# A change to a kernel

A Trainium2 kernel in raw Bass. Each change is traced through the code before it is run; then its result is given, and at the end why.

## The inputs

From the reference program:

~~~python
kernel_name = 'mk_adj_resnorm_d4_adj_256_a24c0c'
~~~

The reference program's inputs, by name, type and shape:

~~~text
x: float32 [4096, 256]
adj: int32 [4096, 4096]
L0_gnn_W: float32 [4, 256, 64]
L0_gnn_a: float32 [4, 128, 1]
L1_gnn_W: float32 [256, 256]
L1_gnn_a1: float32 [64]
L1_gnn_a2: float32 [64]
L2_gnn_W: float32 [256, 256]
L2_gnn_a_src: float32 [256, 1]
L2_gnn_a_dst: float32 [256, 1]
L2_gnn_W_bcdt: float32 [256, 384]
L2_gnn_b_bcdt: float32 [384]
L2_gnn_abp_w: float32 [128, 256]
L2_gnn_abp_b: float32 [256]
L2_gnn_cp_w: float32 [128, 1]
L2_gnn_cp_b: float32 [1]
L2_gnn_W_hz: float32 [256, 1024]
L2_gnn_b_hz: float32 [1024]
L2_gnn_out_w: float32 [512, 256]
L2_gnn_out_b: float32 [256]
L2_gnn_fe1_w: float32 [256, 512]
L2_gnn_fe1_b: float32 [512]
L2_gnn_fe_ln_g: float32 [512]
L2_gnn_fe_ln_b: float32 [512]
L2_gnn_fe2_w: float32 [512, 256]
L2_gnn_fe2_b: float32 [256]
L2_gnn_A: float32 [128]
L2_gnn_D: float32 [1]
L2_gnn_g1_w: float32 [512, 512]
L2_gnn_g1_b: float32 [512]
L2_gnn_g_ln_g: float32 [512]
L2_gnn_g_ln_b: float32 [512]
L2_gnn_g2_w: float32 [512, 256]
L2_gnn_g2_b: float32 [256]
L2_gnn_ln_g: float32 [256]
L2_gnn_ln_b: float32 [256]
L3_gnn_W: float32 [256, 256]
L3_gnn_b: float32 [256]
L3_gnn_a: float32 [256, 1]
~~~

## The kernel

This version passes the check below. Parts that the changes do not touch are left out, as marked.

~~~python
from contextlib import ExitStack
import concourse.bass as bass
from concourse import mybir
ds = bass.ds
ALU = mybir.AluOpType
ACT = mybir.ActivationFunctionType
AX = mybir.AxisListType
RMAX = bass.bass_isa.ReduceOp.max
F32 = mybir.dt.float32
BF16 = mybir.dt.bfloat16
FP8 = mybir.dt.float8e4
U8 = mybir.dt.uint8
U32 = mybir.dt.uint32
I32 = mybir.dt.int32
P = 128
N = 4096
F = 256
T = N // P
QT = 4
QUADS = T // QT
H = 4
D = F // H
# ... lines 23 to 25 left out
GT = 4
GI = GT * P
NG = N // GI
BITS = 8
Q = T // BITS
WORDS = GI // 4
ONE = 0x40404040
BIG = 2.0 ** 60
SLOPES = (0.01, 0.2, 0.2)
EPS = 1e-5
# ... lines 36 to 42 stand in the diff
EI = ET * P
EG = T // ET
# ... lines 45 to 58 stand in the diff
def first_values_before(l):
    return sum(2 * FIRST_CHUNKS for m in TURN if m < l)
B2 = 1.0 - SLOPES[2]
DOWN = 2.0 ** -30
# ... lines 63 to 75 left out
class Chain:
    def __init__(self, sem):
        self.sem, self.start, self.local, self.base = sem, 0, 0, 0
    def enter(self, i, per):
        self.base, self.per, self.local = self.start + i * per, per, 0
    def settle(self):
        self.start += self.local
        self.base, self.local = self.start, 0
# ... lines 84 to 87 left out
    def next(self):
        self.local += 1
        return self.base + self.local
def gnn_kernel(nc, A, out, last_layer=3):
    with ExitStack() as ctx:
        def sb(name, shape, dt=F32):
            return ctx.enter_context(nc.sbuf_tensor(name, shape, dt))
        def sem(name):
            return ctx.enter_context(nc.semaphore(name))
# ... lines 97 to 107 left out
        srow = sb("srow", [P, 2, GI])
        arena = sb("arena", [P, T * F])
        weights = sb("weights", [P, 2, F + 2 * H])
        avec = sb("avec", [P, 2, F])
        bvec = sb("bvec", [P, F])
        scores = sb("scores", [P, 2 * H, T])
        kscores = sb("kscores", [P, H, T])
        kpass = sb("kpass", [P, 2, T])
        emul = sb("emul", [P, 2, H, T])
        cmul = sb("cmul", [P, 2, H, T])
        zrow = sb("zrow", [P, 3, H, T])
        smax = sb("smax", [P, 2, H])
# ... lines 120 to 129 left out
        ident = sb("ident", [P, P])
# ... lines 131 to 140 left out
        class Room:
            def __init__(self, view):
                self.view, self.at = view, 0
            def take(self, *shape):
# ... lines 145 to 147 left out
                piece = self.view[:, self.at:self.at + n]
# ... lines 149 to 204 left out
        bank = [ctx.enter_context(nc.psum_tensor(f"bank{i}", [P, 512], F32)) for i in range(8)]
        ps_a, ps_b, ps_c, ps_d = (bank[i][:, :] for i in (5, 6, 7, 4))
        ps_o1 = [(ps_b, ps_c), (bank[0][:, :], bank[1][:, :])]
        ps_o3 = [(ps_a, ps_c), (bank[0][:, :], bank[1][:, :])]
        ps_o4 = [ps_a, bank[0][:, :]]
        ps_3T, ps_3h = [bank[2][:, :], bank[3][:, :]], [ps_d, ps_b]
        src_dram = [nc.dram_tensor(f"src_dram{l}", [H * T, P], F32)[:, :] for l in range(3)]
        s_x = sem("x_loaded")
        s_w = sem("weights_loaded")
        s_wfix = sem("weights_fixed")
        s_fold = sem("weights_times_a")
        s_adj = [sem("adj_loaded0"), sem("adj_loaded1")]
        s_adjbf = sem("adj_is_bf16")
        s_packmm = sem("pack_matmul")
# ... lines 219 to 221 left out
        s_dve = sem("dve_chain")
# ... lines 223 to 230 left out
        s_xt = sem("xt_made")
        s_hps = sem("h_in_psum")
        s_h = sem("h_made")
# ... lines 234 to 244 stand in the diff
        s_vbig, s_vcast, s_vrest = sem("values_multiplied"), sem("values_cast"), sem("values_rest")
        s_vals = sem("values_made")
        s_srow = [sem("srow_loaded0"), sem("srow_loaded1")]
        s_above = sem("above_made")
        s_sides = sem("sides_made")
        s_unit = sem("unit_multiplied")
# ... lines 251 to 256 left out
        E.weights, E.rows, E.last_row = sem("e_weights_loaded"), sem("e_rows_loaded"), sem("e_ln_b_loaded")
# ... lines 258 to 260 left out
        E.slice, E.bank, E.raw = sem("e_slice_multiplied"), sem("e_bank_done"), sem("e_bank_copied")
# ... lines 262 to 265 left out
        E.whT, E.top, E.exp, E.bdt, E.ba, E.baT, E.hsT = (sem("e_made_" + n) for n in (
# ... lines 267 to 277 left out
        SUMS = NG * H + 1
        @block.sync
        def _(sp):
# ... lines 281 to 295 stand in the diff
                    for s, name in enumerate(("L1_gnn_a1", "L1_gnn_a2")):
                        for hd in range(H):
                            load_vector(avec[:, s, hd * D:(hd + 1) * D], A[name])
                elif l == 2:
                    load_vector(avec[:, 0, :], A["L2_gnn_a_src"][:, 0])
                    load_vector(avec[:, 1, :], A["L2_gnn_a_dst"][:, 0])
                else:
                    load_vector(bvec[:, :], A["L3_gnn_b"])
            def load_adj(t):
                for half in range(2):
                    if t > 0:
                        sp.wait_ge(s_adjbf, t * 2 + (half - 1))
                    sp.dma_start(adj_in[:, half, :], A["adj"][ds(t * P, P), half * 2048:(half + 1) * 2048])\
                        .then_inc(s_adj[half], 16)
            def score_rows(l):
                sp.wait_ge(s_src, l + 1)
                sp.dma_start(src_dram[l], srcT[:, :]).then_inc(s_srcst, 16)
                sp.wait_ge(s_srcst, 16 * (l + 1))
                flat = src_dram[l].rearrange("a b -> (a b)")
                def load(slot, grp):
                    sp.dma_start(srow[:, slot, :], flat[ds(grp * GI, GI)].partition_broadcast(P))\
                        .then_inc(s_srow[slot], 16)
                def load_next(gg, slot):
                    sp.wait_ge(s_above, (gg * 2 + (l * H * NG + slot - 1)) * BITS)
                    load(slot, gg * 2 + slot)
                if l == 2:
                    load(0, 0)
                    load(1, 1)
                    for g in range(2, NG):
# ... lines 325 to 331 stand in the diff
                    for at in range(1, len(FRONT) - 1):
                        for t in packs_of(at - 1):
                            if t > PACKED_FIRST:
                                load_adj(t)
                        p, g = FRONT[at + 1]
                        sp.wait_ge(s_above, at * BITS)
                        load((at + 1) % 2, p * NG + g)
                    first = len(FRONT) // 2
                load_weights(l + 1)
                with sp.Fori(first, H * NG // 2) as gg:
                    for slot in range(2):
                        load_next(gg, slot)
            def e_matrices():
                sp.wait_ge(s_packed, T + CREDIT)
                bcdt = A["L2_gnn_W_bcdt"].rearrange("(k p) f -> p k f", p=P)
                sp.dma_start(m_bdtc[:, :, 0:SD], bcdt[:, :, 0:SD]).then_inc(E.weights, 16)
                sp.dma_start(m_bdtc[:, :, SD:2 * SD], bcdt[:, :, 2 * SD:3 * SD]).then_inc(E.weights, 16)
                for name, m in (("fe1_w", m_fe1), ("W_hz", m_hz), ("fe2_w", m_fe2), ("out_w", m_out),
                                ("g1_w", m_g1)):
                    sp.dma_start(m, A[f"L2_gnn_{name}"].rearrange("(k p) f -> p k f", p=P)).then_inc(E.weights, 16)
                sp.dma_start(m_abp, A["L2_gnn_abp_w"]).then_inc(E.weights, 16)
            def e_rows():
                sp.wait_ge(s_unit, (H + H - 1) * UNITS + CREDIT)
                sp.dma_start(m_g2, A["L2_gnn_g2_w"].rearrange("(k p) f -> p k f", p=P)).then_inc(E.weights, 16)
                sp.dma_start(w_c, A["L2_gnn_W_bcdt"].rearrange("(k p) f -> p k f", p=P)[:, :, SD:2 * SD])\
                    .then_inc(E.rows, 16)
                for dst, src in ((row_A, A["L2_gnn_A"]), (row_cp, A["L2_gnn_cp_w"][:, 0]),
                                 (row_bc, A["L2_gnn_b_bcdt"][SD:2 * SD]),
                                 (row["b_bdt"][:, 0:SD], A["L2_gnn_b_bcdt"][0:SD]),
                                 (row["b_bdt"][:, SD:], A["L2_gnn_b_bcdt"][2 * SD:]),
                                 (c_d, A["L2_gnn_D"]), (c_cp, A["L2_gnn_cp_b"]),
                                 *((row[n], A[f"L2_gnn_{n}"]) for n in ("fe1_b", "g1_b", "out_b", "fe2_b", "g2_b",
                                                                        "ln_g"))):
                    sp.dma_start(dst, src.partition_broadcast(P)).then_inc(E.rows, 16)
                for name, c in (("abp_b", c_abp), ("b_hz", c_hz), ("fe_ln_g", ln_full[:, 0:4]),
                                ("fe_ln_b", ln_full[:, 4:8]), ("g_ln_g", ln_full[:, 8:12]),
# ... lines 368 to 375 stand in the diff
                if l == 1:
                    e_matrices()
                if l < 2:
                    score_rows(l)
                if l == 2:
                    sp.wait_ge(s_h, T * 3 + 1)
                    load_weights(3)
                if l == 1:
                    e_rows()
                if l == 2:
                    sp.wait_ge(s_exps, 3)
                    sp.dma_start(row["ln_b"], A["L2_gnn_ln_b"].partition_broadcast(P)).then_inc(E.last_row, 16)
                    score_rows(2)
                    sp.wait_ge(E.uT, 4 * EG)
# ... lines 390 to 392 left out
            with sp.Fori(0, QUADS) as q:
                sp.wait_ge(s_xmade, q * QT + (T * NORMS[4] + QT))
                sp.dma_start(out[ds(q * (QT * P), QT * P), :].rearrange("(t p) f -> p t f", p=P),
                             x[:, ds(q * QT, QT), :]).then_inc(s_out, 16)
            sp.wait_ge(s_out, 16 * QUADS)
        loaded_weights = [16 * 10, 16 * 19, 16 * 22, 16 * 25]
        E_WEIGHTS, E_ROWS = 16 * 9, 16 * 20
        def value_parts(eng, chain, vtmp, l, kind, j0, n, p, slot):
            big, rest = vtmp[:, 0, 0:n, :], vtmp[:, 1, 0:n, :]
            factor, hd = (emul[:, kind, p:p + 1], p) if l < 3 else (emul[:, 0, 1:2], 2 * p + kind)
# ... lines 403 to 405 left out
            eng.tensor_tensor(big[:, :, 0:D], h[:, ds(j0, n), hd * D:(hd + 1) * D],
                              e.to_broadcast([P, n, D]), ALU.mult).then_inc(chain.sem, 1)
# ... lines 408 to 412 left out
            eng.tensor_tensor(rest, big, part[0], ALU.subtract).then_inc(chain.sem, 1)
# ... lines 414 to 420 left out
        def first_tiles(l, u):
            out = []
            for kind, vtmp in enumerate((vtmp_dve, vtmp_pool)):
                j = slice(u * CHUNK, (u + 1) * CHUNK)
                factor, hd = (emul[:, kind, 0:1, j], 0) if l < 3 else (emul[:, 0, 1:2, j], kind)
# ... lines 426 to 429 left out
        def _(pool):
# ... lines 431 to 445 left out
            def make_rstd(l, q, st=lnst):
                pool.wait_ge(s_var, q + (NORMS[l] * QUADS + 1))
                pool.nop(nofuse=True)
                pool.tensor_scalar(st[:, :, 8:9], st[:, :, 7:8], EPS, None, ALU.add).then_inc(s_pool, 1)
# ... lines 450 to 457 left out
            def global_max(l):
                n = H if l < 2 else 1
                pool.wait_ge(s_pmax, l + 1)
                pool.partition_all_reduce(smax[:, 1, 0:n], smax[:, 0, 0:n], P, RMAX).then_inc(s_max, 1)
            def quotient(l, p, g, par, at=None):
                at = p * NG + g if at is None else at
                pool.wait_ge(s_quot, at + (TURN[l] * H * NG + CREDIT))
                pool.wait_ge(s_sums, at + (TURN[l] * SUMS + 3))
                pool.nop(nofuse=True)
                width = F // PASSES[l]
                dst = h[:, ds(g * GT, GT), p * width:(p + 1) * width]
                if l < 3:
                    c = [cmul[:, s, p:p + 1, ds(g * GT, GT)].rearrange("p a n -> p n a")
                         .to_broadcast([P, GT, C]) for s in range(2)]
                    pool.tensor_tensor(quot[:, 0], sums[:, par, :, 0, :], c[0], ALU.mult)
                    pool.tensor_tensor(quot[:, 1], sums[:, par, :, 1, :], c[1], ALU.mult)\
                        .then_inc(s_pool, 1)
                    pool.wait_ge(s_pool, chain.next())
                    pool.nop(nofuse=True)
                    pool.tensor_tensor(quot[:, 2], quot[:, 0], quot[:, 1], ALU.add).then_inc(s_pool, 1)
                    pool.wait_ge(s_pool, chain.next())
                    pool.nop(nofuse=True)
                    total, inverse = quot[:, 2], quot[:, 0, :, 0:1]
                    pool.tensor_tensor(inverse, total[:, :, D:C], minus_one, ALU.pow)\
                        .then_inc(s_pool, 1)
                    pool.wait_ge(s_pool, chain.next())
                    pool.nop(nofuse=True)
                    done = pool.tensor_tensor(dst, total[:, :, 0:D], inverse.to_broadcast([P, GT, D]), ALU.mult)
                    done.then_inc(s_quot, 1)
                    return
                total = sums[:, par]
                least, inverse = (quot[:, i, :, 0:2].unsqueeze(3) for i in range(2))
                pool.tensor_scalar(least, total[:, :, :, D:C], 2e-38, None, ALU.max).then_inc(s_pool, 1)
                pool.wait_ge(s_pool, chain.next())
                pool.nop(nofuse=True)
                pool.tensor_tensor(quot[:, 1, :, 0:2], quot[:, 0, :, 0:2], minus_one.to_broadcast([P, GT, 2]), ALU.pow)\
                    .then_inc(s_pool, 1)
                pool.wait_ge(s_pool, chain.next())
                pool.nop(nofuse=True)
                pool.tensor_tensor(dst.rearrange("p t (k d) -> p t k d", k=2), total[:, :, :, 0:D],
                                   inverse.to_broadcast([P, GT, 2, D]), ALU.mult).then_inc(s_quot, 1)
            def values_of(l, p, g):
                for kind in range(2):
                    made = value_parts(pool, chain, vtmp_pool, l, kind, g * GT, GT, p, p % 2)
                made.then_inc(s_vals, 1)
            def front():
                values = {0: (0, 1, 2), 1: (3, 4, 5), 2: (6, 7)}
# ... lines 505 to 517 stand in the diff
                links = 3 if l < 3 else 2
                per_group = VALUE_LINKS * 2 + links
                pool.wait_ge(s_vfirst, first_values_before(l) + 2 * FIRST_CHUNKS)
                if l == 0:
                    front()
                for p in range(2 if l == 0 else 0, PASSES[l] - (l == 3)):
                    if p == PASSES[l] - 1:
# ... lines 525 to 530 left out
                        quotient(l, p, NG - 2, 0)
                        make_rstd(l + 1, 0, lnst2[:, 0])
                        quotient(l, p, NG - 1, 1)
                        chain.settle()
                        continue
                    pool.wait_ge(s_unit, p * UNITS + (CREDIT + TURN[l] * H * UNITS))
                    def next_values(g):
# ... lines 538 to 543 stand in the diff
                            chain.enter(g, per_group)
                            next_values(g + 1)
                            quotient(l, p, g, par)
                    chain.leave(NG - 2)
                    next_values(NG - 1)
                    quotient(l, p, NG - 2, 0)
                    quotient(l, p, NG - 1, 1)
# ... lines 551 to 565 left out
            def rstd(stats, waits, at, signal):
                pool.wait_ge(waits, at)
                pool.nop(nofuse=True)
                pool.tensor_scalar(stats[:, 8:9], stats[:, 7:8], EPS, None, ALU.add).then_inc(s_pool, 1)
# ... lines 570 to 572 left out
            def dense2():
# ... lines 574 to 578 left out
                def finish(j):
                    tile = o_diff[j // (EG - 1)]
                    for t in range(ET):
                        pool.wait_ge(E.f_norm, j * ET + t + 1)
                        pool.tensor_tensor(tile[:, t, :], tile[:, t, :], row["ln_g"], ALU.mult).then_inc(s_pool, 1)
                        pool.wait_ge(s_pool, chain.next())
                        pool.tensor_tensor(tile[:, t, :], tile[:, t, :], row["ln_b"], ALU.add).then_inc(s_pool, 1)
                        xt = x[:, j * ET + t, :]
                        pool.wait_ge(s_pool, chain.next())
                        pool.tensor_tensor(xt, xt, tile[:, t, :], ALU.add).then_inc(E.x, 1)
                def parts(j):
# ... lines 590 to 594 left out
                    pool.tensor_tensor(o_base[b], henh[:, j % 2], hs2[:, j % 2], ALU.add).then_inc(E.parts, 1)
                def fuse(j):
                    b = j // (EG - 1)
                    pool.wait_ge(E.gate, j + 1)
                    pool.tensor_scalar(o_gate[b], o_gate[b], 0.5, 0.5, ALU.mult, ALU.add).then_inc(s_pool, 1)
# ... lines 600 to 648 left out
        def _(act):
            def copy_quad_xT(l, q):
                for half in range(2):
                    act.wait_ge(s_xtps, q * 2 + (l * 2 * QUADS + half + 2))
                    act.activation(xT[:, 2 * half:2 * half + 2].rearrange("p t k n -> p (t k n)"), bank[half][:, :],
                                   ACT.Copy).then_inc(s_xt, 1)
            def copy_quad_h(l, q):
                for i in range(QT):
                    act.wait_ge(s_hps, q * QT + (l * T + i + 1))
                    act.activation(h[:, q * QT + i, :], bank[2 + i][:, 0:F], ACT.Copy)
                    act.activation(scores[:, :, q * QT + i], bank[2 + i][:, F:F + 2 * H], ACT.Copy).then_inc(s_h, 1)
            def elu_exp(q):
                act.wait_ge(s_quot, H * NG - NG + CREDIT + q + 1)
                if q >= 3:
                    act.wait_ge(s_eluadd, q - 2)
                act.activation(ex[q % 3], h[:, q * QT:(q + 1) * QT, :], ACT.Relu, scale=-1.0).then_inc(s_elulow, 1)
# ... lines 665 to 684 stand in the diff
                    act.activation(part[i], vtmp[:, i], ACT.Copy).then_inc(s_vcast, 1)
                    yield
            def group(l, p, gg, par, first=False, at=None):
                if at is None:
                    sides, rows = gg * (2 * BITS) + (p * UNITS + par * BITS), gg * 16 + p * (NG // 2) * 16
                else:
                    sides, rows = at * BITS, at // 2 * 16
                def above_of(k, qs):
                    if qs[0] == 0:
                        act.wait_ge(s_sides, sides + (l * H * UNITS + k - 1 + CREDIT))
                        if not first:
                            act.nop(nofuse=True)
                    for q in qs:
                        last = act.activation(above[:, k % 2, q, :], srow[:, par, :], ACT.Relu, scale=BIG,
                                              bias=kpass[:, p % 2, k * Q + q:k * Q + q + 1], saturate=False)
                    if qs[-1] == Q - 1:
                        last.then_inc(s_above, 1)
                def row_there():
                    act.wait_ge(s_srow[par], rows + (l * H * NG // 2 + 1) * 16)
                if not first:
                    row_there()
                    act.nop(nofuse=True)
                    for k in range(BITS):
                        above_of(k, range(Q))
                    return
                for k in range(0, BITS, 2):
# ... lines 711 to 716 stand in the diff
                    next(one)
                    if k > 0:
                        above_of(k + 1, (1,))
                    next(two)
                    next(two)
# ... lines 722 to 730 stand in the diff
            def attention(l):
                scores_of(l, 0)
                if l == 0:
                    scores_of(0, 1)
                    for at, (p, g) in enumerate(FRONT):
                        group(0, p, None, at % 2, first=(at == 0), at=at)
# ... lines 737 to 753 left out
            def row_exp(g):
                act.wait_ge(E.shifted, g + 1)
                act.activation(srow[:, g % 2, :], srow[:, g % 2, :], ACT.Exp, scale=B2 / 2).then_inc(E.rowexp, 1)
            def relu(m):
# ... lines 758 to 762 left out
                if m >= DEPTH:
                    act.wait_ge(E.slice, m - DEPTH + 1)
# ... lines 765 to 770 left out
            def copy_bank(g, it):
                if it < GT - 1:
                    act.wait_ge(E.bank, g * (GT - 1) + it + 1)
                else:
                    act.wait_ge(E.slice, (g + 1) * BITS * Q)
                if g >= 2:
                    act.wait_ge(E.parts, (g - 1) * 2)
                act.activation(attn[:, g % 2, it, :], bank[it][:, 0:VW], ACT.Copy).then_inc(E.raw, 1)
            def dense2():
# ... lines 780 to 789 left out
                def linear(half, ps, gain, shift, lin, tanh, made):
                    for b in (2 * half, 2 * half + 1):
                        src = ps[:, (b % 2) * EI:(b % 2 + 1) * EI]
# ... lines 793 to 834 left out
                for i in range(EG):
                    old, j, g = 2 <= i, i - 2, i // 2
                    for slot in range(SLOTS):
# ... lines 838 to 853 left out
                        if slot == 7:
                            act.wait_ge(E.n3, i + 1)
                            act.activation(baT, ps_d[:, 0:EI], ACT.Copy).then_inc(E.baT, 1)
# ... lines 857 to 904 left out
                gate_tanh(EG - 1)
                for r in range(4, EG):
                    copy_h(r)
# ... lines 908 to 913 stand in the diff
                if l == 1:
                    for q in range(3):
                        elu_exp(q)
                if l < 3:
                    for q in range(QUADS):
                        copy_quad_xT(l, q)
                        if l == 1 and q + 3 < QUADS:
# ... lines 921 to 933 left out
        def _(pe):
            def dense(l, q):
                for half in range(2):
                    for i in (2 * half, 2 * half + 1):
                        if l > 0:
                            pe.wait_ge(s_xmade, q * QT + (NORMS[l] * T + i + 1))
                        for k in range(2):
# ... lines 941 to 946 stand in the diff
                    pe.wait_ge(s_xt, q * 2 + (l * 2 * QUADS + i // 2 + 1))
                    for k in range(2):
                        last = pe.matmul(bank[2 + i][:, 0:width], xT[:, i, k, :], weights[:, k, 0:width],
                                         start=(k == 0), stop=(k == 1))
                    last.then_inc(s_hps, 1)
            def pack_half(t, half, b):
                pe.wait_ge(s_adjbf, t * 2 + half + 1)
                for k in range(half * (BITS // 2), (half + 1) * (BITS // 2)):
                    for q in range(Q):
                        j = k * Q + q - half * (T // 2)
                        last = pe.matmul(bank[b][:, q * P:(q + 1) * P], adj_bf[:, t % 2, half, j * P:(j + 1) * P],
                                         powers[:, k, :], start=(k == 0 and q == 0),
                                         stop=(k == BITS - 1 and q == Q - 1), skip_group_check=True)
                last.then_inc(s_packmm, 1)
            def pack(t):
                pe.wait_ge(s_packed, t + 1)
                for half in range(2):
# ... lines 964 to 969 stand in the diff
                for k in range(BITS):
                    if first and k % 2 == 0:
                        pe.wait_ge(s_vfirst, first_values_before(l) + k + 2)
                    pe.wait_ge(s_sides, at * BITS + (TURN[l] * H * UNITS + k + 1 + CREDIT))
                    pe.nop(nofuse=True)
                    for q in range(Q):
                        v = values[:, slot, k * Q + q, :]
# ... lines 977 to 988 left out
                    last.then_inc(s_unit, 1)
                    if 1 <= k <= 2 * len(packs):
                        n, half = divmod(k - 1, 2)
                        if half == 0:
                            if at == 0:
                                pe.wait_ge(s_src, 1)
                                pe.wait_ge(s_packed, PACKED_FIRST + CREDIT)
                            else:
                                pe.wait_ge(s_banksum, PACKS * (at - 1) + n + 1)
# ... lines 998 to 1011 left out
            def attention(l):
                if l == 0:
                    for at, (p, g) in enumerate(FRONT):
# ... lines 1015 to 1017 left out
                        if at > 0:
                            pe.wait_ge(s_packed, packed_before(at) + CREDIT)
# ... lines 1020 to 1022 left out
            def dense2():
# ... lines 1024 to 1037 left out
                def attend(m):
                    unit, q = divmod(m, Q)
                    g, k = divmod(unit, BITS)
                    if k == BITS - 1:
                        it = q
# ... lines 1043 to 1195 left out
                pe.wait_ge(s_wfix, 4)
# ... lines 1197 to 1209 left out
                g2_product(EG - 1)
                for r in range(4, EG):
                    product3(r)
# ... lines 1213 to 1232 stand in the diff
                dense2()
        @block.vector
        def _(dve):
            chain = Chain(s_dve)
            def fold_weights(l, n):
                k, side = divmod(n, 2)
                col = F + side * H
                dve.wait_ge(s_w, loaded_weights[l])
                if n > 0:
                    dve.wait_ge(s_fold, 7 * l + 2 * n)
                dve.tensor_tensor(prod, weights[:, k, 0:F], avec[:, side, :], ALU.mult).then_inc(s_fold, 1)
# ... lines 1244 to 1249 left out
                last.then_inc(s_fold if n < 3 else s_wfix, 1)
            def convert(t, half):
                dve.wait_ge(s_adj[half], (t + 1) * 16)
                if t >= 2:
                    dve.wait_ge(s_packmm, t * 2 + half - 3 + CREDIT)
                dve.tensor_scalar(adj_bf[:, t % 2, half, :], adj_in[:, half, :], 0, None, ALU.is_gt)\
                    .then_inc(s_adjbf, 1)
            def store_packed(t, b):
                dve.wait_ge(s_packmm, t * 2 + (2 + CREDIT))
                dve.tensor_copy(packed_bytes[:, :, t * P:(t + 1) * P],
                                bank[b][:, :].rearrange("p (q n) -> p q n", q=Q)).then_inc(s_packed, 1)
            def add_to_x(l, q):
                xq, hq = (m[:, q * QT:(q + 1) * QT, :] for m in (x, h))
                dve.wait_ge(s_quot, l * H * NG - NG + CREDIT + q + 1)
                if l == 1:
                    dve.wait_ge(s_eluexp, q + 1)
                    dve.scalar_tensor_tensor(out=ex[q % 3], in0=ex[q % 3], scalar=-1.0, in1=hq, op0=ALU.add,
                                             op1=ALU.max).then_inc(s_dve, 1)
                    dve.wait_ge(s_dve, chain.next())
                    dve.tensor_tensor(xq, xq, ex[q % 3], ALU.add).then_inc(s_eluadd, 1)
                    dve.wait_ge(s_eluadd, q + 1)
                else:
                    dve.tensor_tensor(xq, xq, hq, ALU.add).then_inc(s_dve, 1)
                    dve.wait_ge(s_dve, chain.next())
            def quad_stats(l, q):
# ... lines 1275 to 1277 left out
                last.then_inc(s_dve, 1)
                dve.wait_ge(s_dve, chain.next())
# ... lines 1280 to 1282 left out
            def normalize(l, q):
                st = lnst2[:, q % 2]
                dve.wait_ge(s_rstd, q + (NORMS[l] * QUADS + 1))
# ... lines 1286 to 1313 left out
            def constants2():
# ... lines 1315 to 1323 left out
                dve.wait_ge(E.weights, E_WEIGHTS)
                for k in range(2):
                    dve.tensor_reduce(m_bdtc[:, k, 2 * SD:2 * SD + 1], w_c[:, k, :], AX.X, ALU.add)
                dve.tensor_reduce(ecol[:, 30:31], row_bc, AX.X, ALU.add).then_inc(s_dve, 1)
                dve.wait_ge(s_dve, chain.next())
                dve.tensor_tensor(c_one, c_one, ecol[:, 30:31], ALU.add).then_inc(E.ready, 1)
            def stats2():
                dve.wait_ge(s_h, T * 3 + 1)
                dve.tensor_reduce(smax[:, 0, 0:1], scores[:, H:H + 1, :], AX.X, ALU.max).then_inc(s_pmax, 1)
# ... lines 1333 to 1336 left out
                dve.tensor_scalar(emul[:, 0, 0, :], scores[:, H, :], smax[:, 1, 0:1], None, ALU.subtract)\
                    .then_inc(s_shift, 1)
                shift_row(0)
                dve.wait_ge(s_exps, 3)
# ... lines 1341 to 1343 left out
            def shift_row(g):
                dve.wait_ge(s_srow[g % 2], (g // 2 + (H * NG + 1)) * 16)
# ... lines 1346 to 1348 left out
            def square_row(g):
                dve.wait_ge(E.rowexp, g + 1)
                dve.nop(nofuse=True)
                dve.scalar_tensor_tensor(out=srow[:, g % 2, :], in0=srow[:, g % 2, :], scalar=DOWN,
                                         in1=srow[:, g % 2, :], op0=ALU.mult, op1=ALU.mult).then_inc(E.row, 1)
# ... lines 1354 to 1358 left out
            def weigh(m):
# ... lines 1360 to 1363 left out
                dve.scalar_tensor_tensor(out=w2[:, m % DEPTH, :], in0=w2[:, m % DEPTH, :],
                                         scalar=c_pos[:, jt:jt + 1], in1=edge[:, unit % 2, q, :].bitcast(FP8),
                                         op0=ALU.add, op1=ALU.mult).then_inc(E.w, 1)
# ... lines 1367 to 1372 left out
            def stats(l):
                n = H if l < 3 else 1
                if l < 3:
                    dve.wait_ge(s_h, T * (l + 1) + 1)
                src, dst = scores[:, 0:H, :], scores[:, H:H + n, :] if l < 3 else scores3
                dve.tensor_reduce(smax[:, 0, 0:n], dst, AX.X, ALU.max).then_inc(s_pmax, 1)
# ... lines 1379 to 1384 stand in the diff
                    dve.wait_ge(s_dve, chain.next())
                    dve.wait_ge(s_exps, 4)
                    dve.tensor_tensor(emul[:, 0, 1, :], emul[:, 0, 0, :], zrow[:, 0, 0, :], ALU.mult)\
                        .then_inc(s_emul, 1)
# ... lines 1389 to 1406 stand in the diff
            def banks_ready(l, count):
                dve.wait_ge(s_unit, count * BITS + (TURN[l] * H * UNITS + CREDIT))
                dve.wait_ge(s_quot, count + (TURN[l] * H * NG + CREDIT - 2))
            def evacuate(l, half, slot, count):
                banks_ready(l, count)
                for it in range(GT):
                    last = sum_parts(l, half, slot, it)
                last.then_inc(s_sums, 1)
            LINKS = {0: 2 * BITS, 1: 2 * BITS, 3: 0}
            def output_norm(q, k):
                xq, hq = (m[:, ds(q * QT, QT), :] for m in (x, h))
                if k == 2:
                    dve.wait_ge(s_quot, q + (2 * H * NG + (PASSES[3] - 1) * NG + 1 + CREDIT))
                    dve.tensor_tensor(xq, xq, hq, ALU.add).then_inc(s_dve, 1)
                elif k == 3:
                    dve.wait_ge(s_dve, chain.next())
# ... lines 1423 to 1425 left out
                    last.then_inc(s_dve, 1)
                elif k == 4:
                    dve.wait_ge(s_dve, chain.next())
# ... lines 1429 to 1432 left out
                elif k in (6, 7):
                    dve.wait_ge(s_rstd, q + (NORMS[4] * QUADS + 1))
# ... lines 1435 to 1438 left out
            def group(l, g, gg, par, banks_before, norm=None, first=False, front=None, fold=None):
# ... lines 1440 to 1443 left out
                for k in range(BITS):
                    unit = g * BITS + (TURN[l] * H * UNITS + k)
                    r = k % 2
                    shift = (6 - k, ALU.logical_shift_left) if k <= 6 else (1, ALU.logical_shift_right)
                    if front is None:
# ... lines 1449 to 1461 stand in the diff
                            .then_inc(s_sides, 1)
                        if first and k % 2 == 0:
                            first_rests(l, k // 2)
                        if first and k % 2 == 1:
                            first_lasts(l, k // 2)
                    else:
                        dve.tensor_scalar(edge[:, r], words, shift[0], ONE, shift[1], ALU.bitwise_and)\
# ... lines 1469 to 1474 stand in the diff
                        dve.tensor_tensor(pos[:, r], edge[:, r], above[:, r].bitcast(U32), ALU.bitwise_and)\
                            .then_inc(s_dve, 1)
                        if first and k % 2 == 0:
                            first_lasts(l, k // 2)
                        dve.wait_ge(s_dve, chain.next())
                        dve.tensor_tensor(neg[:, r], edge[:, r], pos[:, r], ALU.bitwise_xor).then_inc(s_sides, 1)
                    if 1 <= k <= GT and banks_before is not None:
                        if k == 1:
                            banks_ready(l, g)
                        summed = sum_parts(l, banks_before, 1 - par, k - 1)
                        if k == GT:
# ... lines 1486 to 1495 stand in the diff
                    if norm is not None:
                        output_norm(norm, k)
            def one_pass(l, p, first=0):
                with dve.Fori(first, NG // 2) as gg:
# ... lines 1500 to 1531 left out
            def dense2():
                def both(name):
                    return row[name].unsqueeze(1).to_broadcast([P, ET, F])
                def stats(tile, st, signal):
                    dve.bn_stats(st[:, 0:6], tile).then_inc(s_dve, 1)
                    dve.wait_ge(s_dve, chain.next())
                    dve.bn_aggr(st[:, 6:8], st[:, 0:6]).then_inc(signal, 1)
                def wide_in(n, ps_made, ps, tile, bias, added, st, signal):
                    dve.wait_ge(ps_made, n + 1)
                    dve.tensor_tensor(tile, ps, row[bias], ALU.add).then_inc(added, 1)
                    dve.wait_ge(added, n + 1)
                    stats(tile, st, signal)
                def norm(n, rstd_made, tile, st, signal):
                    dve.wait_ge(rstd_made, n + 1)
                    dve.tensor_scalar(tile, tile, st[:, 6:7], st[:, 9:10], ALU.subtract, ALU.mult).then_inc(signal, 1)
# ... lines 1547 to 1703 left out
                dve.wait_ge(s_w, loaded_weights[3])
                dve.memset(credits[:, 11:12], 0.0).then_inc(s_wfix, 1)
# ... lines 1706 to 1748 left out
            for it in range(GT):
                dve.memset(bank[it][:, :], 0.0)
                last = dve.memset(bank[GT + it][:, :], 0.0)
            last.then_inc(s_const, 1)
            dve.memset(credits[:, 2:3], 0.0).then_inc(s_sums, 1)
            for l in range(last_layer + 1):
                if l == 3:
                    dense2()
# ... lines 1757 to 1767 stand in the diff
                if l == 2:
                    stats2()
                else:
# ... lines 1771 to 1792 left out
~~~

## The check

Each version is built for the chip and then run in the instruction-level simulator with its race detector on. The run must end, and the outputs must be finite and agree with the reference within bounds. A version can fail by a data race, a semaphore race, a deadlock, NaN or inf, wrong values, a read of memory that it has not written, or a refusal by the build. The simulator fills memory that was never written with NaN and refuses most reads of bytes that still belong to an earlier tile. The race detector takes semaphore waits and drains, with what follows from them, as order. Queue order serves between TensorE's matmuls and transposes, except in the row-tile case below; on another engine it does not order a compute instruction's write after an earlier compute instruction's read, whatever the distance. It also counts as data races, when nothing orders them, two engines on one PSUM bank and 32-partition quadrant, reads included; two matmuls from different row tiles of one tiling mode into one bank and quadrant; and two Pool instructions in which different Q7 cores both read or both write the same 16 partitions, the cores being counted from each operand's start partition. A wait on an engine's compute instruction covers its earlier compute instructions. Most reads of SBUF or PSUM bytes last written under another tensor's name are refused, padding included.

## Change 1, to the kernel above

~~~diff
--- before.py
+++ after.py
@@ -36,7 +36,9 @@
 CHUNK = 8
 FIRST_CHUNKS = T // CHUNK
 UNITS = NG * BITS
-PACKED_FIRST = QUADS
+PACKED_FIRST = 7
+X_PIECES = 4
+PACKED_WOVEN = 5
 DI = 512
 SD = 128
 ET = 2
@@ -45,14 +47,13 @@
 CREDIT = 2
 NORMS = {1: 0, 2: 1, 4: 2}
 TURN = {0: 0, 1: 1, 3: 2}
-FRONT = [(0, 0), (0, 1), (0, 2), (0, 3), (0, 4), (1, 0), (0, 5), (0, 6), (0, 7), (1, 1)]
+FRONT = [(0, 0), (0, 1), (0, 2), (0, 3), (1, 0), (0, 4), (0, 5), (0, 6), (1, 1), (0, 7)]
 PACKS = 3
-PACKING = (T - PACKED_FIRST) // PACKS
+def packed_before(at):
+    return min(PACKED_FIRST + at * PACKS, T)
 def packs_of(at):
-    return range(PACKED_FIRST + at * PACKS, PACKED_FIRST + (at + 1) * PACKS) if at < PACKING else ()
-def packed_before(at):
-    return PACKED_FIRST + min(at, PACKING) * PACKS
-assert all(packed_before(at) >= (g + 1) * GT for at, (p, g) in enumerate(FRONT)) and packed_before(PACKING) == T
+    return range(packed_before(at), packed_before(at + 1))
+assert all(packed_before(at) >= (g + 1) * GT for at, (p, g) in enumerate(FRONT))
 PASSES = {0: H, 1: H, 3: H // 2}
 def values_before(l):
     return sum((H - 1) * NG for m in TURN if m < l)
@@ -234,11 +235,14 @@
         s_tanhin = sem("tanh_in_made")
         s_tanh = sem("tanh_made")
         s_srcps = sem("src_in_psum")
+        s_rowps = sem("first_row_in_psum")
         s_src = sem("src_transposed")
         s_srcst = sem("src_stored")
         s_pmax = sem("partition_max")
         s_max = sem("max_made")
         s_shift = sem("shifts_made")
+        s_rowshift = sem("row_shifts_made")
+        s_rowexp = sem("row_factors_made")
         s_exps = sem("exps_made")
         s_emul = sem("layer3_weights_made")
         s_vfirst = sem("dve_values_made")
@@ -281,15 +285,6 @@
             def load_vector(dst, src):
                 sp.dma_start(dst, src.partition_broadcast(P)).then_inc(s_w, 16)
             def load_weights(l):
-                if l == 0:
-                    for k in range(2):
-                        sp.dma_start(weights[:, k, 0:F].rearrange("p (h d) -> p h d", h=H),
-                                     A["L0_gnn_W"][:, k * P:(k + 1) * P, :].rearrange("h p d -> p h d"))\
-                            .then_inc(s_w, 16)
-                    for s in range(2):
-                        for hd in range(H):
-                            load_vector(avec[:, s, hd * D:(hd + 1) * D], A["L0_gnn_a"][hd, s * D:(s + 1) * D, 0])
-                    return
                 sp.dma_start(weights[:, :, 0:F], A[f"L{l}_gnn_W"].rearrange("(k p) f -> p k f", p=P))\
                     .then_inc(s_w, 16)
                 if l == 1:
@@ -325,7 +320,6 @@
                         sp.wait_ge(E.relu, (g - 1) * (BITS * Q))
                         load(g % 2, g)
                     return
-                load(0, 0)
                 load(1, NG * FRONT[1][0] + FRONT[1][1] if l == 0 else 1)
                 first = 1
                 if l == 0:
@@ -368,8 +362,12 @@
                                 ("g_ln_b", ln_full[:, 12:16])):
                     sp.dma_start(c, A[f"L2_gnn_{name}"].rearrange("(c p) -> p c", p=P),
                                  allow_slow_non_contiguous=True).then_inc(E.rows, 16)
-            sp.dma_start(x[:, :, :], A["x"].rearrange("(t p) f -> p t f", p=P)).then_inc(s_x, 16)
-            load_weights(0)
+            for i in range(X_PIECES):
+                piece = slice(i * (T // X_PIECES), (i + 1) * (T // X_PIECES))
+                sp.dma_start(x[:, piece, :], A["x"].rearrange("(t p) f -> p t f", p=P)[:, piece, :]).then_inc(s_x, 16)
+            for s in range(2):
+                for hd in range(H):
+                    load_vector(avec[:, s, hd * D:(hd + 1) * D], A["L0_gnn_a"][hd, s * D:(s + 1) * D, 0])
             for t in range(PACKED_FIRST + 1):
                 load_adj(t)
             for l in range(4):
@@ -505,13 +503,15 @@
                 for at, (p, g) in enumerate(FRONT[:-1]):
                     for v in values.get(at, ()):
                         values_of(0, 1, v)
+                    if at == 0:
+                        pool.wait_ge(s_rowexp, 1)
                     quotient(0, p, g, at % 2, at)
-                pool.wait_ge(s_unit, (NG + 1) * BITS + CREDIT)
-                for g in range(2):
+                pool.wait_ge(s_unit, len(FRONT) * BITS + CREDIT)
+                values_of(0, 2, 0)
+                quotient(0, *FRONT[-1], 1, len(FRONT) - 1)
+                values_of(0, 2, 1)
+                for g in range(2, NG):
                     values_of(0, 2, g)
-                for g in range(1, NG):
-                    if g > 1:
-                        values_of(0, 2, g)
                     quotient(0, 1, g, g % 2)
                 chain.settle()
             def attention(l):
@@ -538,6 +538,8 @@
                         values_of(l, p + 1, g)
                     next_values(0)
                     chain.settle()
+                    if l == 1 and p == 0:
+                        pool.wait_ge(s_rowexp, 2)
                     with pool.Fori(0, NG // 2 - 1) as gg:
                         for par in range(2):
                             g = gg * 2 + par
@@ -665,20 +667,26 @@
                 act.wait_ge(s_elulow, q + 1)
                 act.activation(ex[q % 3], ex[q % 3], ACT.Exp, scale=-1.0).then_inc(s_eluexp, 1)
             def stats(l):
+                if l < 2:
+                    act.wait_ge(s_rowps, l + 1)
+                    act.activation(srow[:, 0, :], bank[5][:, :], ACT.Copy).then_inc(s_srow[0], 16)
                 if l < 3:
                     act.wait_ge(s_srcps, l + 1)
                     act.activation(srcT[:, :], bank[4][:, 0:P], ACT.Copy).then_inc(s_src, 1)
                 act.wait_ge(s_shift, l + 1)
-                e, c = (m[:, :, :, :].rearrange("p k h t -> p k (h t)") for m in (emul, cmul))
+                e = emul[:, :, :, :].rearrange("p k h t -> p k (h t)")
                 if l == 2:
                     act.activation(b_col, emul[:, 0, 0, :], ACT.Exp)
                     act.activation(emul[:, 1, 0, :], emul[:, 0, 0, :], ACT.Exp, scale=SLOPES[2]).then_inc(s_exps, 1)
                 elif l < 3:
                     act.activation(e[:, 1], e[:, 0], ACT.Exp, scale=SLOPES[l])
-                    act.activation(e[:, 0], e[:, 0], ACT.Exp)
-                    act.activation(c, c, ACT.Exp).then_inc(s_exps, 1)
+                    act.activation(e[:, 0], e[:, 0], ACT.Exp).then_inc(s_exps, 1)
                 else:
                     act.activation(emul[:, 0, 0, :], emul[:, 0, 0, :], ACT.Exp).then_inc(s_exps, 1)
+            def row_factors(l):
+                act.wait_ge(s_rowshift, 4 * (l + 1))
+                c = cmul[:, :, :, :].rearrange("p k h t -> p k (h t)")
+                act.activation(c, c, ACT.Exp).then_inc(s_rowexp, 1)
             def first_cast(l, u, i):
                 for kind, (vtmp, _, _, part) in enumerate(first_tiles(l, u)):
                     act.wait_ge((s_vbig, s_vrest)[i], first_values_before(l) + 2 * u + kind + 1)
@@ -711,6 +719,9 @@
                     one, two = (first_cast(l, k // 2, i) for i in range(2))
                     if k > 0:
                         above_of(k, range(Q))
+                    else:
+                        row_there()
+                        above_of(k, (0, 1))
                     next(one)
                     if k > 0:
                         above_of(k + 1, (0,))
@@ -722,9 +733,9 @@
                     if k > 0:
                         above_of(k + 1, (2, 3))
                     else:
-                        row_there()
-                        above_of(k, range(Q))
+                        above_of(k, (2, 3))
                         above_of(k + 1, range(Q))
+                        row_factors(l)
             def scores_of(l, p):
                 act.activation(kpass[:, p % 2, :], kscores[:, p, :], ACT.Copy).then_inc(s_kpass, 1)
                 act.wait_ge(s_kpass, p + (l * H + 1))
@@ -908,6 +919,9 @@
                     if r + 2 < EG:
                         copy_xT(r + 2)
                     tanh3(r)
+            for k in range(2):
+                act.dma_start(weights[:, k, 0:F].rearrange("p (h d) -> p h d", h=H),
+                              A["L0_gnn_W"][:, k * P:(k + 1) * P, :].rearrange("h p d -> p h d")).then_inc(s_w, 16)
             for l in range(last_layer + 1):
                 if l == 3:
                     dense2()
@@ -941,6 +955,8 @@
                             last = pe.transpose(bank[half][:, (i % 2 * 2 + k) * P:(i % 2 * 2 + k + 1) * P],
                                                 x[:, q * QT + i, k * P:(k + 1) * P], ident[:, :])
                     last.then_inc(s_xtps, 1)
+                if q == 0:
+                    pe.wait_ge(s_wfix, l + 1)
                 pe.wait_ge(s_h, q * QT + (l * T + 1))
                 width = F + 2 * H
                 for i in range(QT):
@@ -964,6 +980,11 @@
                     pack_half(t, half, 6 + t % 2)
             def src_rows(l):
                 pe.wait_ge(s_h, T * (l + 1) + 1)
+                if l < 2:
+                    for it in range(GT):
+                        last = pe.transpose(bank[5][:, it * P:(it + 1) * P],
+                                            scores[:, 0, it:it + 1].to_broadcast([P, P]), ident[:, :])
+                    last.then_inc(s_rowps, 1)
                 pe.transpose(bank[4][:, 0:P], scores[:, 0:H, :].rearrange("p h t -> p (h t)"), ident[:, :])\
                     .then_inc(s_srcps, 1)
             def group(l, slot, par, at, packs=(), first=False):
@@ -1213,20 +1234,22 @@
                     if r + 2 < EG:
                         across3(r + 2)
             pe.wait_ge(s_const, 2)
-            pe.wait_ge(s_x, 16)
             for i, signal in enumerate((s_unit, s_unit, s_packmm, s_packmm, s_xtps)):
                 pe.transpose(bank[i][:, 0:P], ident[:, :], ident[:, :]).then_inc(signal, 1)
             for l in range(last_layer + 1):
                 if l == 3:
                     dense2()
                 if l < 3:
-                    pe.wait_ge(s_wfix, l + 1)
                     for q in range(QUADS):
+                        if l == 0 and q % (QUADS // X_PIECES) == 0:
+                            pe.wait_ge(s_x, 16 * (q // (QUADS // X_PIECES) + 1))
                         dense(l, q)
-                        if l == 0:
-                            pack(q)
-                if l < 3:
+                        if l == 0 and 1 <= q <= PACKED_WOVEN:
+                            pack(q - 1)
                     src_rows(l)
+                    if l == 0:
+                        for t in range(PACKED_WOVEN, PACKED_FIRST):
+                            pack(t)
                 if l != 2:
                     attention(l)
             if last_layer == 2:
@@ -1379,6 +1402,10 @@
                 dve.wait_ge(s_max, l + 1)
                 top = smax[:, 1, 0:n].unsqueeze(2).to_broadcast([P, n, T])
                 shifted = dve.tensor_tensor(emul[:, 0, 0:n, :], dst, top, ALU.subtract)
+                if l < 2:
+                    dve.tensor_scalar(kscores[:, :, :], dst, BIG, None, ALU.mult).then_inc(s_shift, 1)
+                    dve.wait_ge(s_exps, l + 1)
+                    return
                 if l == 3:
                     shifted.then_inc(s_shift, 1)
                     dve.tensor_scalar(zrow[:, 0, 0, :], sums3, 0.0, None, ALU.not_equal).then_inc(s_dve, 1)
@@ -1389,18 +1416,17 @@
                     chain.settle()
                     dve.wait_ge(s_emul, 1)
                     return
+            def row_factors(l):
+                src, top = scores[:, 0:H, :], smax[:, 1, 0:H].unsqueeze(2).to_broadcast([P, H, T])
                 z, az, m = (zrow[:, i] for i in range(3))
-                dve.tensor_tensor(z, src, top, ALU.add).then_inc(s_dve, 1)
-                dve.wait_ge(s_dve, chain.next())
-                dve.tensor_scalar(az, z, SLOPES[l], None, ALU.mult).then_inc(s_dve, 1)
-                dve.wait_ge(s_dve, chain.next())
-                dve.tensor_tensor(m, z, az, ALU.max).then_inc(s_dve, 1)
-                dve.wait_ge(s_dve, chain.next())
+                dve.tensor_tensor(z, src, top, ALU.add).then_inc(s_rowshift, 1)
+                dve.wait_ge(s_rowshift, 4 * l + 1)
+                dve.tensor_scalar(az, z, SLOPES[l], None, ALU.mult).then_inc(s_rowshift, 1)
+                dve.wait_ge(s_rowshift, 4 * l + 2)
+                dve.tensor_tensor(m, z, az, ALU.max).then_inc(s_rowshift, 1)
+                dve.wait_ge(s_rowshift, 4 * l + 3)
                 dve.tensor_tensor(cmul[:, 0], z, m, ALU.subtract)
-                dve.tensor_tensor(cmul[:, 1], az, m, ALU.subtract)
-                dve.tensor_scalar(kscores[:, :, :], dst, BIG, None, ALU.mult).then_inc(s_shift, 1)
-                chain.settle()
-                dve.wait_ge(s_exps, l + 1)
+                dve.tensor_tensor(cmul[:, 1], az, m, ALU.subtract).then_inc(s_rowshift, 1)
             def sum_parts(l, half, slot, it):
                 parts = bank[GT * half + it][:, 0:2 * KW].rearrange("p (k a c) -> p k c a", k=2, a=PARTS)
                 return dve.tensor_reduce(sums[:, slot, it, :, :], parts, AX.X, ALU.add)
@@ -1449,13 +1475,16 @@
                         words = packed[:, :, ds(gg * (2 * WORDS) + par * WORDS, WORDS)]
                     else:
                         words = packed[:, :, front * WORDS:(front + 1) * WORDS]
-                    if front is not None and g > 0 and packs_of(g - 1) and k == 0:
-                        store_packed(packs_of(g - 1)[PACKS - 1], GT * par + PACKS - 1)
+                    if front is not None and g > 0 and k == 0:
+                        if len(packs_of(g - 1)) == PACKS:
+                            store_packed(packs_of(g - 1)[PACKS - 1], GT * par + PACKS - 1)
                         dve.wait_ge(s_packed, packed_before(g) + CREDIT)
                     if first and k == 0:
                         dve.memset(credits[:, 2:3], 0.0).then_inc(s_sums, 1)
                     if first and k % 2 == 0:
                         first_products(l, k // 2)
+                    if l == 0 and first and k == 0:
+                        store_packed(PACKED_WOVEN, 6 + PACKED_WOVEN % 2)
                     if l == 3:
                         dve.wait_ge(s_unit, unit - 1 + CREDIT)
                         dve.tensor_scalar(edge[:, r], words, shift[0], ONE, shift[1], ALU.bitwise_and)\
@@ -1469,6 +1498,8 @@
                             .then_inc(s_dve, 1)
                         if first and k % 2 == 0:
                             first_rests(l, k // 2)
+                        if first and k == 0:
+                            row_factors(l)
                         dve.wait_ge(s_dve, chain.next())
                         dve.wait_ge(s_above, unit + 1)
                         dve.wait_ge(s_unit, unit - 1 + CREDIT)
@@ -1486,10 +1517,12 @@
                             summed.then_inc(s_sums, 1)
                         elif front is not None and packs_of(g):
                             summed.then_inc(s_banksum, 1)
-                    if front is not None and packs_of(g):
-                        if k < 2 * PACKS:
+                    if front is not None:
+                        if l == 0 and first and k == 0:
+                            store_packed(PACKED_WOVEN + 1, 6 + (PACKED_WOVEN + 1) % 2)
+                        if k < 2 * len(packs_of(g)):
                             convert(packs_of(g)[k // 2], k % 2)
-                        if k in (4, 6):
+                        if k in (4, 6) and k // 2 - 2 < len(packs_of(g)):
                             store_packed(packs_of(g)[k // 2 - 2], GT * (1 - par) + k // 2 - 2)
                     if fold is not None and k >= GT:
                         fold_weights(fold, k - GT)
@@ -1757,11 +1790,10 @@
                 if l == 0:
                     for n in range(4):
                         fold_weights(0, n)
-                    for t in range(PACKED_FIRST + 1):
-                        if t < PACKED_FIRST:
-                            for half in range(2):
-                                convert(t, half)
-                        if t > 0:
+                    for t in range(PACKED_FIRST):
+                        for half in range(2):
+                            convert(t, half)
+                        if 1 <= t <= PACKED_WOVEN:
                             store_packed(t - 1, 6 + (t - 1) % 2)
                 elif l < 3:
                     between(l)
~~~

### Trace

1. The diff, in order.
- Constants: `PACKED_FIRST` 8→7, `X_PIECES = 4`, `PACKED_WOVEN = 5`. `FRONT` is reordered, and `packs_of` is clipped at `T`.
- Semaphores `s_rowps`, `s_rowshift` and `s_rowexp` are added.
- sync: the layer 0 weight DMAs leave, `load(0, 0)` goes for layers 0 and 1, and x arrives in four DMAs on `s_x`.
- Pool: new `s_rowexp` waits, and the tail of `front()` is reordered.
- ScalarE: bank 5 is copied to `srow[:, 0, :]` with +16 on `s_srow[0]`. `row_factors` runs the exp of `cmul`. Casts and `above` are interleaved anew, and two weight DMAs are issued.
- TensorE: four broadcast transposes into bank 5, a moved `s_wfix` wait, x waits per piece, and packs woven one quad later.
- VectorE: `stats` is split, with `row_factors` in the first unit. Packs 5 and 6 are stored there, and converts and stores are guarded by `len(packs_of(g))`.

2. Constants by hand. `packed_before(at)` = 7, 10, 13, 16, 19, 22, 25, 28, 31, 32 for at = 0..9. `packs_of(0)` is 7, 8, 9; `packs_of(4)` is 19, 20, 21; `packs_of(7)` is 28, 29, 30; `packs_of(8)` is 31 alone; `packs_of(9)` is empty. The assert holds: at=1 needs 8 and has 10, at=3 needs 16 and has 16, at=5 (g=4) needs 20 and has 22, at=7 (g=6) needs 28 and has 28, at=9 (g=7) needs 32 and has 32.

3. First row through TensorE. Does bank 5 clash with `bank[2 + i]`, i=3? `pe.wait_ge(s_h, T * (l + 1) + 1)` covers ScalarE's last read of it. The transpose of a column repeated 128 times puts `scores[p, 0, it]` at column p of every partition, which is row 0, group 0. The old DMA brought the same row. ScalarE copies it before `s_src`, and `pe.wait_ge(s_src, 1)` at at=0 precedes packs into banks 4 to 6. That hazard closes.

4. Count on `s_srow[0]`. The activation adds 16, so `row_there()` at l=0 needs 16 and gets it. The next slot 0 load follows `sp.wait_ge(s_above, at * BITS)` with at=1. For l=1 the copy waits `s_rowps` 2, after layer 0 is finished. The Trainium skill says compute semaphores go by 1, but shows no refusal of a 16; this remains a small build risk.

5. Row factors. VectorE raises `s_rowshift` four times per layer with waits at 4l+1..4l+3, and ScalarE waits 4(l+1). VectorE reaches `row_factors(l)` before its `s_above` wait, so ScalarE's wait after `above_of(1, ...)` has no cycle. Pool waits `s_rowexp` 1 before its first quotient of layer 0, and 2 before that of layer 1. `zrow` in layer 1 is rewritten after Pool's `s_quot`, which follows `s_rowexp`. Ordered.

6. Opening packs. `convert(6, 0)` waits `s_packmm` 12-3+2=11 and `convert(6, 1)` waits 12; pack 4 gives 10 halves plus 2 credits. TensorE runs pack 4 at q=5, needing `s_packed` 5 = credits 2 + stores 0..2. Packs 5 and 6 need 6 and 7, and stores 0..4 give 7. VectorE stores 5 and 6 in unit 0, which yields the 9 that TensorE wants at k=1. No cycle here.

7. Pool tail. `FRONT[-1]` is (0, 7), at=9, par 1. After `s_unit` 82 all ten front groups are done, so layer 0 slot 0 values may be overwritten for p=2. Quotients then run at 10..15 with par g%2, matching g=2..7. (1,0) and (1,1) are done at at=4 and 8. Closed.

8. x pieces. TensorE waits `s_x` 16, 32, 48, 64 while four DMAs on one queue are in flight with +16 each. The skill's DMA page says completion is not FIFO, and that a later DMA's early engine increments can fill an earlier count. So 16 need not mean that piece 0 landed. This is a real fault by the chip's rules; whether the simulator's detector reports it for same-queue DMAs is not shown. `s_w`, by contrast, is waited in layer 0 only at its full 160 across the two issuing queues.

9. Adjacency loads, the producer side of step 2. Question: is every tile 0..31 loaded? The opening loop `for t in range(PACKED_FIRST + 1): load_adj(t)` issues 0..7. The rest come from

`for at in range(1, len(FRONT) - 1): for t in packs_of(at - 1): if t > PACKED_FIRST: load_adj(t)`

With ten entries, at = 1..8. First trip: `packs_of(0)`, tiles 8 and 9. Middle trip at=5: `packs_of(4)`, 19..21. Last trip at=8: `packs_of(7)`, 28..30. `packs_of(8)` = 31 would need at=9, which the loop does not reach. In the old code `packs_of(7)` was 29..31, so the same bound sufficed.

10. Does another line load tile 31? After the loop come `first = len(FRONT) // 2`, `load_weights(l + 1)` and the row loop; all printed, none loads adjacency. The unseen sync lines stand behind layer 2 work. So `s_adj[0]` and `s_adj[1]` stop at 31*16 = 496.

11. Consumer. At front group 8, `if k < 2 * len(packs_of(g)): convert(packs_of(g)[k // 2], k % 2)` with length 1 gives `convert(31, 0)` at k=0, whose first line is `dve.wait_ge(s_adj[half], (t + 1) * 16)` = 512. Nobody supplies it. VectorE stops, so `s_sides` ceases, TensorE stops in group 8, ScalarE stops at its `s_sides` wait, and sync and Pool wait behind them. The VectorE call over FRONT is in left-out lines, but the printed `dve.wait_ge(s_packed, packed_before(g) + CREDIT)` asks 34 at g=9, which also requires tile 31. Either way it hangs.

12. Weighing. The missing tile 31 load is certain on every schedule. The `s_x` partial waits come earlier in the run but depend on how same-queue DMAs are treated by the detector. The +16 on an activation is minor. The forecast is a hang in the front of layer 0, with a semaphore race on `s_x` as the second possibility.

Verdict before the run: it deadlocks (chance of passing: 3 in 100).

### Result

The version failed with a semaphore race.

~~~text
SemaphoreRace: PE (I-8436) waits for semaphore $100 x_loaded >= 16, which can be met by SP (I-52) (incremented it to 16) and also by SP (I-55) (incremented it to 64): on hardware the wait may pass after either.
~~~

## Trying a fix

Step 8 found it: PE wants `x_loaded` >= 16, which SP's I-52 reaches, while I-55 ends at 64; no wait orders the four piece loads. Each piece needs its own semaphore. The tile 31 load missing in steps 9 to 11 is mended too.

~~~diff
--- before.py
+++ after.py
@@ -211,5 +211,5 @@
         ps_3T, ps_3h = [bank[2][:, :], bank[3][:, :]], [ps_d, ps_b]
         src_dram = [nc.dram_tensor(f"src_dram{l}", [H * T, P], F32)[:, :] for l in range(3)]
-        s_x = sem("x_loaded")
+        s_x = [sem(f"x_loaded{i}") for i in range(X_PIECES)]
         s_w = sem("weights_loaded")
         s_wfix = sem("weights_fixed")
@@ -331,4 +331,6 @@
                         sp.wait_ge(s_above, at * BITS)
                         load((at + 1) % 2, p * NG + g)
+                    for t in packs_of(len(FRONT) - 2):
+                        load_adj(t)
                     first = len(FRONT) // 2
                 load_weights(l + 1)
@@ -365,5 +367,6 @@
             for i in range(X_PIECES):
                 piece = slice(i * (T // X_PIECES), (i + 1) * (T // X_PIECES))
-                sp.dma_start(x[:, piece, :], A["x"].rearrange("(t p) f -> p t f", p=P)[:, piece, :]).then_inc(s_x, 16)
+                sp.dma_start(x[:, piece, :], A["x"].rearrange("(t p) f -> p t f", p=P)[:, piece, :])\
+                    .then_inc(s_x[i], 16)
             for s in range(2):
                 for hd in range(H):
@@ -1243,5 +1246,5 @@
                     for q in range(QUADS):
                         if l == 0 and q % (QUADS // X_PIECES) == 0:
-                            pe.wait_ge(s_x, 16 * (q // (QUADS // X_PIECES) + 1))
+                            pe.wait_ge(s_x[q // (QUADS // X_PIECES)], 16)
                         dense(l, q)
                         if l == 0 and 1 <= q <= PACKED_WOVEN:
~~~

Each x semaphore has one DMA and one full count of 16. After the `for at in range(1, len(FRONT) - 1)` loop, `packs_of(8)` loads tile 31 once `s_adjbf` shows tile 30 converted in front group 7, before group 8 needs it, so no cycle forms. Three more semaphores are used. What remains is a left-out use of `s_x`, or a hidden fault in the new row, pack or exp code, none of which recounts as broken. Chance of passing: 80 in 100.

The patched version passed the check.

The run confirms the two repairs together: no race on the x loads and no hang for want of tile 31. It does not show that the unpatched version would have hung, and the patched version was not run on a chip. The patch cures the race at the price of three more semaphores: the four loads stay in flight together. A wait in `sync` between the loads would also do, at the cost of that overlap.

## Why change 1 failed

For a wait for at least a count, an uncounted increment that could stand in for a counted one is safe only when it is ordered after the wait or after the increments that the wait counted. The later pieces' increments were ordered after neither; sharing one queue does not help, since a DMA's packets may be spread over engines that finish independently, as the Trainium skill's DMA page has it. Before the change one DMA loaded all of x, so the wait for 16 asked for the full count.

A chip would be exposed too: `dense(0, q)` could transpose parts of `x` that have not landed. The same page reports such stale partitions on trn2 for DMAs that shared a semaphore. This kernel on a chip: not run.

The trace in hindsight. Step 8 found the fault and its mechanism, then left it open: "whether the simulator's detector reports it for same-queue DMAs is not shown". Step 12 ranked it below the hang on that doubt. The check lists a semaphore race as a failure and states no exception for one queue. The wait at q=0 also precedes every TensorE `dense` and all of FRONT, so it is met long before group 8.

Steps 9 to 11 recount correctly. That hang is likely a real second fault, masked in the first run and not run alone: the patched version loads tile 31, so its pass does not test the hang.

Step 4's build risk from +16 on an activation was no obstacle: the patched version keeps that line.

To carry over. When one load is split into several DMAs in flight on one semaphore, check every wait for less than the full total. Unless the uncounted increments are ordered after that wait or after the counted ones, give each piece its own semaphore or wait for the full total, even on one queue. When a race and a hang are both found, rank the race first if its wait comes earlier in the run.
